# A change to a kernel

A Trainium2 kernel in raw Bass. Each change is traced through the code before it is run; then its result is given, and at the end why.

## The inputs

From the reference program:

~~~python
kernel_name = 'mk_vit_tower_cls_d1_tok_img512_r4_3752cc'
~~~

The reference program's inputs, by name, type and shape:

~~~text
x: float32 [64, 2, 104, 104]
cls_tok: float32 [1, 1, 128]
L0_tok_gamma: float32 [10, 104, 104]
L0_tok_beta: float32 [10, 104, 104]
L0_tok_W: float32 [128, 10, 8, 8]
L0_tok_b: float32 [128]
L0_attn_Wq: float32 [64, 128]
L0_attn_Wk: float32 [64, 128]
L0_attn_Wv: float32 [128, 128]
L0_attn_Wgk1: float32 [16, 128]
L0_attn_Wgk2: float32 [64, 16]
L0_attn_bgk2: float32 [64]
L0_attn_gnorm_w: float32 [32]
L0_attn_Wg: float32 [128, 128]
L0_attn_Wo: float32 [128, 128]
L0_ffn_router_w: float32 [128, 8]
L0_ffn_w1: float32 [8, 128, 512]
L0_ffn_b1: float32 [8, 512]
L0_ffn_w2: float32 [8, 512, 128]
L0_ffn_b2: float32 [8, 128]
L0_ffn_gamma: float32 [8, 128]
L0_ffn_beta: float32 [8, 128]
~~~

## The kernel

This version passes the check below. Parts that the changes do not touch are left out, as marked.

~~~python
from contextlib import ExitStack
import numpy as np
import concourse.bass as bass
from concourse import mybir
DT = mybir.dt
ALU = mybir.AluOpType
ACT = mybir.ActivationFunctionType
AX_X = mybir.AxisListType.X
F32, F16, BF16, I32, U32 = DT.float32, DT.float16, DT.bfloat16, DT.int32, DT.uint32
BATCH, CH, SIDE, PATCH, HALF = 64, 2, 104, 8, 4
GRID = SIDE // PATCH
HGRID = GRID + 1
ROWLEN = PATCH * SIDE
NSHIFT = 5
E_DIM = 128
TOK = GRID * GRID + 1
CHUNK = TOK // 2
NTOK = BATCH * TOK
GROUP = 8
NGROUP = BATCH // GROUP
MROWS, HROWS = GROUP * GRID, GROUP * HGRID
GTOK = GROUP * TOK
PAIRS = BATCH // 2
GPAIRS = GROUP // 2
PT = 2 * TOK
PTILES = -(-PT // 128)
PREST = PT - 128 * (PTILES - 1)
PCOLS = 128 * PTILES
NH, HK, HV = 4, 16, 32
NK = NH * HK
ROWS = 4
NEXP, FF = 8, 512
FC = FF // 128
# ... lines 34 to 41 stand in the diff
REGION = NTOK + SLOT
NTILE = (2 * NTOK + NEXP * (SLOT - 1)) // SLOT
NTILE += NTILE % 2
XW = 130
PAD_ID = 2 * NTOK
LAST_TILE_LAG = 5
NBLOCK = -(-(NTILE + LAST_TILE_LAG) // XBUF)
W_SCALE = 256.0
N_CONCAT = float(CH * NSHIFT * SIDE * SIDE)
EPS_TOK, EPS_LN, EPS_GN, EPS_FFN = 1e-7, 1e-5, 1e-5, 1e-6
def const_layout():
    cols, at = {}, 0
    for name, n in (
# ... lines 55 to 57 left out
        ("tiles_k", 43), ("one_row", 128),
# ... lines 59 to 93 left out
    put("tiles_k")[:] = SLOT * np.arange(43)
    put("one_row")[:] = 1
    return c
def need(eng, sem, value):
    if not isinstance(value, int) or value > 0:
        eng.wait_ge(sem, value)
ARENA_WORDS = 30800
# ... lines 101 to 104 left out
class Chain:
# ... lines 106 to 109 left out
    def link(self, ins):
        self.n += 1
        ins.then_inc(self.sem, 1)
        self.eng.wait_ge(self.sem, self.base + self.n)
    def step(self, ins):
        self.n += 1
        ins.then_inc(self.sem, 1)
# ... lines 117 to 122 left out
def build(nc, a, out_rows):
# ... lines 124 to 126 left out
    y_dram = nc.dram_tensor("y_tokens", (2 * NTOK, E_DIM), F32, kind="Internal").ap()
    with ExitStack() as ctx:
# ... lines 129 to 133 left out
        def con(name, p=128):
            x, y = cols[name]
            return cst[0:p, x:y]
# ... lines 137 to 148 left out
        class Arena:
            def __init__(self, home=arena, at=0, end=ARENA_WORDS):
                self.home, self.at, self.end = home, at, end
            def take(self, *shape, dt=F32):
                n = int(np.prod(shape))
                words = n if dt in (F32, I32, U32) else (n + 1) // 2
                v = self.home[:, self.at:self.at + words]
                self.at += words
                assert self.at <= self.end, self.at
                if dt is not F32:
                    v = v.bitcast(dt)
                if len(shape) > 1:
                    names = " ".join(f"d{i}" for i in range(len(shape)))
                    v = v.rearrange(f"p ({names}) -> p {names}", **{f"d{i}": s for i, s in enumerate(shape)})
                return v
# ... lines 164 to 166 left out
        xm = [A0.take(CH * ROWLEN) for _ in range(2)]
        xh = [A0.take(CH * ROWLEN) for _ in range(2)]
        xmn = [A0.take(GRID, CH * PATCH, PATCH) for _ in range(2)]
        xhn = [A0.take(HGRID, CH * PATCH, PATCH) for _ in range(2)]
# ... lines 171 to 174 left out
        h_words = PAIRS * PTILES * E_DIM
        AP_ = Arena(h[:, :, :, :].rearrange("p a c n -> p (a c n)"), GPAIRS * PTILES * E_DIM, h_words)
        wn = AP_.take(NSHIFT, CH * PATCH * PATCH)
        wn2 = AP_.take(6, E_DIM)
        wgk1 = AP_.take(E_DIM)
        wgk2t = AP_.take(E_DIM)
        bc = AP_.take(E_DIM)
        bet_t, bt_t = AP_.take(NSHIFT, TOK), AP_.take(PCOLS)
        gb = [AP_.take(CH * ROWLEN) for _ in range(2)]
        b1_n = AP_.take(128)
        gbp = [AP_.take(GRID, CH * PATCH, PATCH) for _ in range(2)]
        A1 = Arena()
        xn = A1.take(PTILES, E_DIM)
        xn_t = A1.take(PT)
        e_gk = A1.take(PT)
        e_dk, l_dk, cum, grow = (A1.take(TOK) for _ in range(4))
        def two(*shape, **kw):
            return [A1.take(*shape, **kw) for _ in range(2)]
# ... lines 193 to 195 left out
        val = two(4, E_DIM)
        att = A1.take(NH, 4, CHUNK)
        k_tok = A1.take(128)
        state = A1.take(128)
        o_sq, fac = (A1.take(PT) for _ in range(2))
        o_f = A1.take(PCOLS)
        rs1 = A1.take(PAIRS * PTILES)
        bns2, mv2 = A1.take(PTILES, 6), A1.take(PTILES, 2)
        rs2, rstd2, nb2 = A1.take(PTILES), A1.take(PTILES), A1.take(PTILES)
        row = [A1.take(2, PTILES, XW) for _ in range(ROWS)]
        xn2_t = A1.take(PCOLS)
        lg, mx = A1.take(PTILES, NEXP), A1.take(PTILES, 8)
        mi = A1.take(PTILES, 8, dt=U32)
        ef, oh = A1.take(PTILES, 2), A1.take(PTILES, 2, NEXP)
        om = A1.take(PTILES + 1, NEXP, dt=BF16)
        earlier_tok, same_tile = A1.take(128, dt=BF16), A1.take(128, dt=BF16)
        base, pos, pp = A1.take(NEXP), A1.take(PTILES, NEXP), A1.take(PTILES, 2, NEXP)
        slot_f, dif, edif, den = A1.take(PTILES, 2), A1.take(PTILES), A1.take(PTILES), A1.take(PTILES)
        slot_i = [A1.take(PTILES, 2, dt=I32) for _ in range(ROWS)]
        ids = A1.take(2, PTILES)
        swap = A1.take(PTILES)
        done_f = A1.take(1)
        cnt = A1.take(NEXP)
        cnt_all, pad_f = A1.take(NEXP), A1.take(NEXP)
        pad_i = A1.take(NEXP, dt=I32)
        pad_row = A1.take(2, XW)
        more, ntiles, tile_end, skip = A1.take(NEXP, 43), A1.take(NEXP), A1.take(NEXP), A1.take(NEXP)
        past, skipped, tab_f = A1.take(NEXP), A1.take(NEXP), A1.take(2)
        assert A1.at <= PHASE1_WORDS, A1.at
        A2 = Arena()
        A2.at = PHASE1_WORDS
        b2_all, gam_all, bet_all = (A2.take(NEXP, E_DIM) for _ in range(3))
        w1_hi, w1_lo = A2.take(NEXP, FF, dt=F16), A2.take(NEXP, FF, dt=F16)
        w2_sb = A2.take(NEXP, FC, E_DIM)
        w1_raw = A2.take(NEXP, FF)
        at = A2.at
        A3 = Arena()
        A3.at = at - NEXP * FF
        x_sl = [A3.take(2, XW) for _ in range(XBUF)]
        x_hi, x_lo = [A3.take(SLOT, dt=F16) for _ in range(2)], [A3.take(SLOT, dt=F16) for _ in range(2)]
        hid = [A3.take(FC, SLOT)]
        assert A3.at <= at
# ... lines 238 to 253 stand in the diff
        y_high = A4.take(NSUM * SUM_ROWS, E_DIM)
        assert A4.at <= at - NEXP * FF
        tile_tab = sb("tile_tab", [1, XBUF * NBLOCK + 1], I32)
        expert_tab = sb("expert_tab", [1, NBLOCK, 2 * XBUF], I32)
        b1_t = sb("b1_t", [128, NEXP * FC])
        ps = [ctx.enter_context(nc.psum_tensor(f"ps{i}", [128, 512], F32)) for i in range(8)]
        names = (
            "c_loaded c_rest cleared wn_loaded gam_loaded bet_loaded w_loaded small_loaded xl0 xl1 edge_done dsum_done asum_done "
            "stat_ps var_done h_out h1_stored h1_loaded ln1_stats ln1_rstd xn_ready xnt_ps xnt_sb qk_ps carry_ps g_ps v_ps "
            "l_ready scan_done e_ready g_copied g_ready v_ready qk_ready sc_ps att_ready kt_ps kt_ready "
            "st_ps state_ready o_ps sq_ready ms_ps lms_ready u_ready fac_ready o_ready ao_ps h1_ready "
            "ln2_stats ln2_rstd xn2_ready xn2t_ps xn2t_sb lg_ps om_ready dif_ready edif_ready rk_ps "
            "slots_ready rank_used lg_ready max_ready best_ready pos_ready gate_done row_copied sc0 sc1 sc2 sc3 "
# ... lines 267 to 273 stand in the diff
        S = {n: sem(n) for n in names}
        high_loaded = [sem(f"high_loaded{n}") for n in range(len(HIGH_PARTS))]
        x_loaded = [S["xl0"], S["xl1"]]
        SPARE[:] = [sem("passed")]
# ... lines 278 to 284 stand in the diff
        LOGITS = PCOLS
        RANKS = LOGITS + NEXP * PTILES
        def pairs(eng, chain, base, step):
            for p in range(PAIRS + LAST_LAG):
                def at(lag, work, *args):
                    q = p - lag
                    if 0 <= q < PAIRS:
                        work(q, q % 2, *args)
                chain.start(base)
                step(at)
                base += chain.n
            return base
        STEADY_TILES = range(2 * XBUF, NTILE // XBUF * XBUF)
        def tiles(eng, chain, base, steps, step):
            experts, loads = [], []
            def iteration(i, u, n):
                if n == 0:
                    regs = [eng.alloc_register(name=f"expert_{len(loads)}_{r}") for r in range(2 * XBUF)]
                    loads.append(regs)
                    experts[:] = [bass.RuntimeValue.of_register_unchecked(r, min_val=0, max_val=NEXP - 1) for r in regs]
                    eng.load(regs, expert_tab[0:1, bass.ds(u, 1), :].rearrange("p o e -> p (o e)"))
                def at(lag, work, *args):
                    q = i - lag
                    if not isinstance(q, int) or 0 <= q < NTILE:
                        work(q, (n - lag) % XBUF, u + (n - lag) // XBUF, experts[XBUF + n - lag], *args)
                step(at)
            for i in range(STEADY_TILES.start):
                chain.start(base)
                iteration(i, i // XBUF, i % XBUF)
                base += chain.n
            u0 = STEADY_TILES.start // XBUF
            with eng.Fori(u0, STEADY_TILES.stop // XBUF) as u:
                for n in range(XBUF):
                    chain.start(base + (XBUF * u + (n - XBUF * u0)) * steps)
                    iteration(XBUF * u + n, u, n)
                    assert chain.n == steps, chain.n
            base += steps * len(STEADY_TILES)
            for i in range(STEADY_TILES.stop, NTILE + LAST_TILE_LAG):
                chain.start(base)
                iteration(i, i // XBUF, i % XBUF)
                base += chain.n
            return base
        def pad_experts(eng, experts):
# ... lines 328 to 330 left out
            for r in regs:
                first = bass.RuntimeValue.of_register_unchecked(r, min_val=0, max_val=NEXP * REGION - SLOT)
                eng.dma_start(xs_dram[bass.ds(first, SLOT), :].rearrange("(p s) w -> p (s w)", s=2),
                              pad_row.rearrange("p s w -> p (s w)")).then_inc(S["pad_gone"], 16)
        def expert_sync(sp):
            sp.wait_ge(S["y_full"], PAIRS)
            sp.dma_start(w1_raw, a["L0_ffn_w1"].rearrange("e d f -> d e f")).then_inc(S["w1_loaded"], 16)
            for e in range(NEXP):
                sp.dma_start(w2_sb[:, e], a["L0_ffn_w2"][e].rearrange("(c f) n -> f c n", c=FC)).then_inc(S["fw_loaded"], 16)
            for dst, name in ((b2_all, "L0_ffn_b2"), (gam_all, "L0_ffn_gamma"), (bet_all, "L0_ffn_beta")):
                src = a[name].rearrange("(o e) n -> o e n", o=1).to_broadcast([128, NEXP, E_DIM])
                sp.dma_start(dst, src).then_inc(S["fw_loaded"], 16)
            sp.wait_ge(S["pad_ready"], 2)
            sp.dma_start(xs_dram[NEXP * REGION:NEXP * REGION + SLOT, :].rearrange("(s p) w -> p s w", s=2), pad_row)\
              .then_inc(S["pad_stored"], 16)
            sp.wait_ge(S["pad_stored"], 16)
            with sp.Fori(0, PAIRS) as p:
                sp.wait_ge(S["h1_ready"], p + 1)
                full = 128 * (PTILES - 1)
                sp.dma_start(h1_dram[bass.ds(p * PT, full), :].rearrange("(c r) n -> r c n", r=128),
                             h[:, bass.ds(p, 1), 0:PTILES - 1, :].rearrange("p o c n -> p (o c) n")).then_inc(S["h1_stored"], 16)
                sp.dma_start(h1_dram[bass.ds(p * PT + full, PREST), :],
                             h[0:PREST, bass.ds(p, 1), PTILES - 1, :].rearrange("p o n -> p (o n)")).then_inc(S["h1_stored"], 16)
            pad_experts(sp, range(0, NEXP // 2))
            sp.wait_ge(S["tab_ready"], 1)
            sp.wait_ge(S["w1_split"], NEXP)
            for sc in scattered:
                sp.wait_ge(sc, 32 * PTILES * PAIRS // ROWS)
            sp.wait_ge(S["pad_gone"], 16 * NEXP)
            def load(i, n):
                need(sp, S["y_ready"], i - XBUF + 1)
                r = sp.value_load(tile_tab[0:1, bass.ds(i, 1)], min_val=0, max_val=NEXP * REGION)
                sp.dma_start(x_sl[n], xs_dram[bass.ds(r, SLOT), :].rearrange("(s p) w -> p s w", s=2))\
                  .then_inc(x_sl_loaded[n], 16)
            for n in range(XBUF):
                load(n, n)
            sp.wait_ge(S["h1_stored"], 32 * PAIRS)
            sp.dma_start(h1_rows, h1_dram.rearrange("(p j) n -> p (j n)", p=128)).then_inc(S["h1_loaded"], 16)
            with sp.Fori(1, NTILE // XBUF) as u:
                for n in range(XBUF):
                    load(XBUF * u + n, n)
# ... lines 372 to 384 stand in the diff
        def out_rows_of(c):
            return h1_rows[:, SUM_ROWS * E_DIM * c:SUM_ROWS * E_DIM * (c + 1)].rearrange("p (j n) -> p j n", n=E_DIM)
        def half_rows(eng, g, par, b):
            img = a["x"][bass.ds(g * GROUP + b, 1)]
# ... lines 389 to 391 left out
        def edge_rows(eng, g, par):
            edge = HALF * SIDE
            imgs = a["x"][bass.ds(g * GROUP, GROUP)]
# ... lines 395 to 400 left out
        def _(sp):
            part = cols["causal"][0]
            sp.dma_start(cst[:, 0:part], a["consts"][:, 0:part]).then_inc(S["c_loaded"], 16)
            def main_rows(g, par, b):
                img = a["x"][bass.ds(g * GROUP + b, 1)]
# ... lines 406 to 423 left out
            def load_group(g, par):
                need(sp, S["xmn_done"], g - 1)
                need(sp, S["xhn_done"], g - 1)
# ... lines 427 to 437 left out
        def _(pool):
# ... lines 439 to 449 left out
            def after(name, pair, each=1, part=1):
                if pair < PAIRS:
                    pool.wait_ge(S[name], each * pair + part)
            def scatter(p, n):
# ... lines 454 to 456 left out
                for t in range(PTILES):
                    rows = 128 if t < PTILES - 1 else PREST
                    for k in range(2):
# ... lines 460 to 462 left out
                            after("max_ready", p + 1)
                        elif (t, k) == (1, 1):
                            after("om_ready", p + 1)
                        elif (t, k) == (2, 0):
# ... lines 467 to 474 stand in the diff
            pool.wait_ge(S["base_ready"], 1)
            pool.memset(pad_row[:, :, 0:129], 0.0).then_inc(S["pad_ready"], 1)
            pool.memset(pad_row[:, :, 129:130], float(PAD_ID)).then_inc(S["pad_ready"], 1)
            for p in range(PAIRS):
                scatter(p, p % ROWS)
            pool.wait_ge(S["fw_loaded"], 16 * (NEXP + 3))
            pool.wait_ge(S["pad_gone"], 16 * NEXP)
            def with_bias(i, n, u, e):
                pool.wait_ge(x_sl_loaded[n], 16 * u + 16)
                need(pool, S["t_ready"], i - 1)
                apart(pool)
                b2 = b2_all[:, bass.ds(e, 1), :].to_broadcast([128, 2, E_DIM])
                pool.tensor_tensor(x_b2[n % 2], x_sl[n][:, :, 0:E_DIM], b2, ALU.add).then_inc(S["xb_ready"], 1)
            def scatter_y(i, n, u, e):
                pool.wait_ge(S["y_ready"], i + 1)
# ... lines 490 to 507 stand in the diff
            def patch_transposes(k, flat, done):
                pe.wait_ge(S[flat], 1)
                for j in range(GRID):
                    ins = pe.transpose(ps[2 + 2 * k + j // 7][:, 65 * (j % 7):65 * (j % 7) + 65],
# ... lines 512 to 547 left out
            def transpose_fill(g, par, k):
                if k == 0:
                    pe.wait_ge(S["xmn_done"], g + 1)
                if k == 4:
                    pe.wait_ge(S["xhn_done"], g + 1)
                    pe.wait_ge(S["xen_done"], g + 1)
                need(pe, S["tr_free"], 8 * g + k - 3)
# ... lines 555 to 557 left out
                ins.then_inc(S["tr_full"], 1)
            def y_tiles(g, par, k):
                if k == 0:
                    pe.wait_ge(S["tr_free"], 8 * g + 8)
                for j in range(2 * k, 2 * k + 2):
# ... lines 563 to 572 left out
                    if t == PTILES - 1:
                        ins.then_inc(S["y_full"], 1)
# ... lines 575 to 616 left out
            def front_transpose(p, par):
                if p == 1:
                    pe.wait_ge(S["h_added"], PAIRS)
# ... lines 620 to 693 left out
            def mean_squares(p, par):
                pe.wait_ge(S["sq_ready"], p + 1)
                need(pe, S["h1_ready"], p)
                pe.matmul(ps[5][:, 0:PT], con("meanv"), o_sq, start=True, stop=True).then_inc(S["ms_ps"], 1)
# ... lines 698 to 703 left out
            def route_transpose(p, par):
                pe.wait_ge(S["xn2_ready"], PTILES * p + PTILES)
                need(pe, S["rank_used"], p)
                for t in range(PTILES):
                    ins = pe.transpose(ps[7][:, 128 * t:128 * t + 128], row[p % ROWS][:, 0, t, 0:128], ident)
# ... lines 709 to 742 left out
            for _ in range(7):
                keep_clock(2)
            pairs(pe, Chain(pe, None), 0, iteration)
            pe.wait_ge(S["cnt_ready"], 1)
            pe.matmul(ps[0][:, 0:NEXP], con("one_row", 1), cnt[0:1, :], start=True, stop=True).then_inc(S["cnt_ps"], 1)
# ... lines 748 to 754 stand in the diff
            pe.wait_ge(S["fw_loaded"], 16 * (NEXP + 3))
            copies = []
            def own(e):
                copies.append(pe.alloc_register(name=f"expert_copy_{len(copies)}"))
                pe.reg_mov(copies[-1], e)
                return bass.RuntimeValue.of_register_unchecked(copies[-1], min_val=0, max_val=NEXP - 1)
            def slots_transpose(i, n, u, e):
                pe.wait_ge(x_sl_loaded[n], 16 * u + 16)
                need(pe, S["xlo_ready"], i - 1)
                for k in range(2):
                    ins = pe.transpose(ps[n % 2][:, 128 * k:128 * k + 128], x_sl[n][:, k, 0:E_DIM], ident)
                ins.then_inc(S["xt_ps"], 1)
            def hidden(i, n, u, e):
# ... lines 768 to 770 left out
                need(pe, S["h_ready"], 4 * (i - 2) + 2)
                for c in range(FC):
                    if c == 2:
                        need(pe, S["h_ready"], 4 * (i - 2) + 4)
                    o = ps[2 + 2 * m + c // 2][:, SLOT * (c % 2):SLOT * (c % 2) + SLOT]
                    f = slice(128 * c, 128 * c + 128)
                    hi = w1_hi[:, bass.ds(e, 1), f].rearrange("p o f -> p (o f)")
                    lo = w1_lo[:, bass.ds(e, 1), f].rearrange("p o f -> p (o f)")
                    pe.matmul(o, hi, x_hi[m], start=True, stop=False)
                    pe.matmul(o, hi, x_lo[m], start=False, stop=False)
                    pe.matmul(o, lo, x_hi[m], start=False, stop=True).then_inc(S["h_ps"], 1)
            def second_layer(i, n, u, e):
                m = n % 2
                e = own(e)
                pe.wait_ge(S["h_ready"], 4 * i + 4)
                need(pe, S["t_ready"], i - 1)
                for k in range(2):
                    for c in range(FC):
                        ins = pe.matmul(ps[6 + m][:, 128 * k:128 * k + 128], hid[m][:, c, 128 * k:128 * k + 128],
                                        w2_sb[:, bass.ds(e, 1), c, :].rearrange("p o n -> p (o n)"),
                                        start=c == 0, stop=c == FC - 1)
                ins.then_inc(S["w2_ps"], 1)
# ... lines 793 to 798 left out
        def _(dve):
# ... lines 800 to 854 left out
            def stats_small(g):
# ... lines 856 to 859 left out
                dve.tensor_tensor(st[0:HROWS, 10:12], m[:, :, 1], st[0:HROWS, 8:10], ALU.subtract).then_inc(S["var_done"], 1)
            def shifts(g):
                m = st[0:HROWS, 4:8].rearrange("r (k a) -> r k a", k=2)
                dve.wait_ge(S["rstd0_done"], g + 1)
# ... lines 864 to 866 left out
                dve.scalar_tensor_tensor(st[0:HROWS, 16:18], m[:, :, 0], -1.0, st[0:HROWS, 14:16],
                                         ALU.mult, ALU.mult).then_inc(S["nb_done"], 1)
            def normalise_edges(g, par):
                dve.wait_ge(S["nb_done"], g + 1)
                need(dve, S["tr_full"], 8 * g - 8)
                dve.tensor_scalar(xhn[par][0:HROWS, 0:HGRID:HGRID - 1], xe[0:HROWS], st[0:HROWS, 14:15], st[0:HROWS, 16:17],
                                  ALU.mult, ALU.add).then_inc(S["xen_done"], 1)
            def scale_fill(g, par, k):
                dve.wait_ge(S["tr_full"], 8 * g + k + 1)
# ... lines 876 to 881 left out
                if k < 4:
                    j0, j1 = MAIN_FILLS[k]
                    v = ps[k][:, 0:MROWS * (j1 - j0)].rearrange("p (j b i) -> p b i j", b=GROUP, i=GRID)
                    put(0, j0, j1, v).then_inc(S["tr_free"], 1)
# ... lines 886 to 888 left out
                for s in range(1, NSHIFT):
# ... lines 890 to 893 left out
                    ins.then_inc(S["tr_free"] if s == NSHIFT - 1 else S["dch"], 1)
                    ch.n += s < NSHIFT - 1
            def tokens_out(g, k):
                dve.wait_ge(S["y_full"], GPAIRS * g + k + 1)
                src = ps[TOKEN_BANKS[(GPAIRS * g + k) % len(TOKEN_BANKS)]][:, 0:PCOLS].rearrange("p (t n) -> p t n", t=PTILES)
                hp = h[:, bass.ds(GPAIRS * g + k, 1), :, :].rearrange("p o t n -> p (o t) n")
                dve.tensor_tensor(hp, src, bt[:, :, :], ALU.add).then_inc(S["h_added"], 1)
# ... lines 901 to 963 left out
            dve.scalar_tensor_tensor(nb1[:, :], mv1[:, :, 0], -1.0, rstd1[:, :], ALU.mult, ALU.mult).then_inc(S["nb1_ready"], 1)
            R = slice(0, CHUNK)
            dve.wait_ge(S["c_rest"], 16)
            def ln2_stats(p, par):
                dve.wait_ge(S["h1_ready"], p + 1)
                apart(dve)
                for t in range(PTILES):
                    ch.step(dve.bn_stats(bns2[:, t], h[:, bass.ds(p, 1), t, :].rearrange("p o n -> p (o n)")))
                ch.settle()
                for t in range(PTILES):
                    ins = dve.bn_aggr(mv2[:, t], bns2[:, t])
                    if t < PTILES - 1:
                        ch.step(ins)
                ins.then_inc(S["ln2_stats"], 1)
            def ln2_shift(p, par):
                dve.wait_ge(S["ln2_rstd"], p + 1)
                dve.scalar_tensor_tensor(nb2, mv2[:, :, 0], -1.0, rstd2, ALU.mult, ALU.mult).then_inc(S["nb2_ready"], 1)
            def scan(p, par):
                dve.wait_ge(S["l_ready"], p + 1)
                need(dve, S["e_ready"], 2 * p)
                dve.tensor_tensor_scan(cum, con("reset"), l_dk, 0.0, ALU.mult, ALU.add).then_inc(S["scan_done"], 1)
            def decayed(p, par):
# ... lines 986 to 988 left out
                for n in range(2):
                    dve.scalar_tensor_tensor(qd[par][:, n, :], ps[1][:, TOK:2 * TOK], con("eo")[:, n:n + 1], decay[par],
                                             ALU.mult, ALU.mult).then_inc(S["qk_ready"], 1)
                dve.tensor_tensor(kd[par], ps[1][:, 2 * TOK:3 * TOK], grow, ALU.mult).then_inc(S["qk_ready"], 1)
            def masked(p, par, n):
# ... lines 994 to 998 left out
                mask = con("causal", CHUNK).unsqueeze(1).unsqueeze(1).to_broadcast([CHUNK, 2, 2, CHUNK])
                dve.tensor_tensor(dst, src, mask, ALU.mult).then_inc(S["att_ready"], 1)
            def gated(p, par):
                dve.wait_ge(S["sq_ready"], p + 1)
                need(dve, S["ao_ps"], p)
                dve.tensor_tensor(o_f[:, 0:PT], ps[4][:, 0:PT], gate[par], ALU.mult).then_inc(S["og_ready"], 1)
            def log_factor(p, par):
                dve.wait_ge(S["lms_ready"], p + 1)
                dve.wait_ge(S["g_ready"], p + 1)
                dve.scalar_tensor_tensor(fac, fac, -0.5, l_g[par], ALU.mult, ALU.subtract).then_inc(S["u_ready"], 1)
            def factored(p, par):
                dve.wait_ge(S["fac_ready"], p + 1)
                dve.wait_ge(S["og_ready"], p + 1)
                dve.tensor_tensor(o_f[:, 0:PT], o_f[:, 0:PT], fac, ALU.mult).then_inc(S["o_ready"], 1)
            def residual(p, par):
# ... lines 1014 to 1025 stand in the diff
            def best_logits(p, par):
                dve.wait_ge(S["lg_ready"], p + 1)
                apart(dve)
                for c in range(PTILES):
                    ins = dve.max(mx[:, c], lg[:, c])
                    if c < PTILES - 1:
                        ch.step(ins)
                ins.then_inc(S["max_ready"], 1)
            def best_experts(p, par):
                dve.wait_ge(S["max_ready"], p + 1)
                apart(dve)
                ch.step(dve.max_index(mi[:, 0], mx[:, 0], lg[:, 0]))
                dve.tensor_tensor(dif[:, :], mx[:, :, 1], mx[:, :, 0], ALU.subtract).then_inc(S["dif_ready"], 1)
                for c in range(1, PTILES):
                    ins = dve.max_index(mi[:, c], mx[:, c], lg[:, c])
                    if c < PTILES - 1:
                        ch.step(ins)
                ins.then_inc(S["best_ready"], 1)
            def one_hot(p, par):
                dve.wait_ge(S["best_ready"], p + 1)
                ch.link(dve.tensor_copy(ef[:], mi[:, :, 0:2]))
                ch.step(dve.tensor_tensor(swap[:, :], ef[:, :, 0], ef[:, :, 1], ALU.is_gt))
# ... lines 1048 to 1050 left out
                ch.link(dve.tensor_tensor(oh[:].rearrange("p c k e -> p (c k) e"), ex, ef3, ALU.is_equal))
                dve.tensor_tensor(om[:, 0:PTILES], oh[:, :, 0], oh[:, :, 1], ALU.add).then_inc(S["om_ready"], 1)
            def positions(p, par):
                dve.wait_ge(S["rk_ps"], p + 1)
                dve.wait_ge(S["edif_ready"], p + 1)
                need(dve, scattered[p % ROWS], 32 * PTILES * (p // ROWS))
                b4 = base[:, :].unsqueeze(1).to_broadcast([128, PTILES, NEXP])
                rk = ps[7][:, RANKS:RANKS + NEXP * PTILES].rearrange("p (c e) -> p c e", c=PTILES)
                ch.step(dve.tensor_tensor(pos[:], rk, b4, ALU.add))
                ch.step(dve.tensor_scalar(den[:, :], edif[:, :], 1.0, None, ALU.add))
                dve.scalar_tensor_tensor(row[p % ROWS][:, 0, :, 129], swap[:, :], float(NTOK), ids[:, 0, :],
                                         ALU.mult, ALU.add).then_inc(S["pos_ready"], 1)
            def gates(p, par):
                dve.wait_ge(S["pos_ready"], p + 1)
                p4 = pos[:].unsqueeze(2).to_broadcast([128, PTILES, 2, NEXP])
                ch.step(dve.tensor_tensor(pp[:], oh[:], p4, ALU.mult))
                dve.tensor_tensor(base[:, :], base[:, :], ps[7][:, RANKS + NEXP * PTILES:RANKS + NEXP * (PTILES + 1)], ALU.add).then_inc(S["rank_used"], 1)
                ch.step(dve.reciprocal(row[p % ROWS][:, 0, :, 128], den[:, :]))
                dve.scalar_tensor_tensor(row[p % ROWS][:, 1, :, 129], swap[:, :], -float(NTOK), ids[:, 1, :],
                                         ALU.mult, ALU.add).then_inc(S["gate_done"], 1)
            def place(p, par):
                dve.wait_ge(S["gate_done"], p + 1)
                ch.step(dve.tensor_reduce(slot_f[:], pp[:], AX_X, ALU.add))
                ch.step(dve.tensor_tensor(row[p % ROWS][:, 1, :, 128], row[p % ROWS][:, 0, :, 128], edif[:, :], ALU.mult))
                ch.link(dve.tensor_scalar(ids[:, :, :], ids[:, :, :], float(PT), None, ALU.add))
                dve.tensor_copy(slot_i[p % ROWS][:], slot_f[:]).then_inc(S["slots_ready"], 1)
            def iteration(at):
# ... lines 1078 to 1088 left out
                at(4, best_experts)
                at(3, ln2_shift)
                at(4, one_hot)
                at(2, factored)
                at(1, masked, 2)
# ... lines 1094 to 1100 stand in the diff
            ch.link(dve.memset(o_f[:, PT:PCOLS], 0.0))
            dve.tensor_copy(ids[:, 0, :], con("tokid")).then_inc(S["base_ready"], 1)
            dve.wait_ge(S["base_ready"], 1)
            ch.link(dve.tensor_scalar(ids[:, 1, :], con("tokid"), float(NTOK), None, ALU.add))
            ch.link(dve.tensor_copy(earlier_tok, con("before")))
            ch.link(dve.tensor_copy(same_tile, con("one_row")))
            dbase = pairs(dve, ch, dbase + ch.n, iteration)
            ch.start(dbase)
            dve.tensor_tensor(cnt[:, :], base[:, :], con("region"), ALU.subtract).then_inc(S["cnt_ready"], 1)
            dve.wait_ge(S["cnt_ps"], 1)
            ch.link(dve.tensor_copy(cnt_all, ps[0][:, 0:NEXP]))
            ch.link(dve.tensor_tensor(pad_f[0:1, :], cnt_all[0:1, :], con("region", 1), ALU.add))
            dve.tensor_copy(pad_i[0:1, :], pad_f[0:1, :]).then_inc(S["pad_first"], 1)
            c1 = cnt_all[:, :].unsqueeze(2).to_broadcast([128, NEXP, 43])
            k1 = con("tiles_k").unsqueeze(1).to_broadcast([128, NEXP, 43])
# ... lines 1116 to 1123 stand in the diff
            ch.link(dve.tensor_scalar(past, tile_end[:, :], tile_no, None, ALU.is_le))
            ch.link(dve.tensor_tensor(skipped, past, skip[:, :], ALU.mult))
            ch.link(dve.tensor_reduce(tab_f[:, 0:1], past, AX_X, ALU.add))
            ch.link(dve.tensor_reduce(tab_f[:, 1:2], skipped, AX_X, ALU.add))
            ch.link(dve.scalar_tensor_tensor(tab_f[:, 1:2], tile_no, float(SLOT), tab_f[:, 1:2], ALU.mult, ALU.add))
            ch.link(dve.tensor_scalar(tab_f[:, 1:2], tab_f[:, 1:2], float(NEXP * REGION), None, ALU.min))
            dve.tensor_scalar(tab_f[:, 0:1], tab_f[:, 0:1], float(NEXP - 1), None, ALU.min).then_inc(S["tab_f_ready"], 1)
            ch.link(dve.memset(expert_tab[:, :, :], 0))
            dve.wait_ge(S["tab_ps"], 1)
            by_block = ps[1][0:1, 0:XBUF * NBLOCK].rearrange("p (u n) -> p u n", n=XBUF)
# ... lines 1134 to 1139 stand in the diff
            dve.wait_ge(S["fw_loaded"], 16 * (NEXP + 3))
            def lower_half(i, n, u, e):
                m = n % 2
                dve.wait_ge(S["xhi_ready"], i + 1)
                need(dve, S["h_ps"], 4 * (i - 1))
                dve.tensor_tensor(x_lo[m], ps[m][:, 0:SLOT], x_hi[m], ALU.subtract).then_inc(S["xlo_ready"], 1)
            def sums(i, n, u, e):
                m = n % 2
                dve.wait_ge(S["w2_ps"], i + 1)
                dve.wait_ge(S["xb_ready"], i + 1)
                need(dve, S["norm_ready"], i - 1)
                dve.tensor_tensor(res[m], ps[6 + m][:, 0:SLOT].rearrange("p (k n) -> p k n", k=2), x_b2[m],
                                  ALU.add).then_inc(S["t_ready"], 1)
            def tile_stats(i, n, u, e):
                dve.wait_ge(S["t_ready"], i + 1)
                need(dve, S["rstd3_stats"], i)
                ch.step(dve.bn_stats(bns3[:, 0], res[n % 2][:, 0, :]))
                dve.bn_stats(bns3[:, 1], res[n % 2][:, 1, :]).then_inc(S["bns3_ready"], 1)
            def tile_moments(i, n, u, e):
# ... lines 1159 to 1161 left out
                ch.step(dve.bn_aggr(mv3[:, 0], bns3[:, 0]))
                dve.bn_aggr(mv3[:, 1], bns3[:, 1]).then_inc(S["rstd3_stats"], 1)
            def gated_rstd(i, n, u, e):
                dve.wait_ge(S["rstd3_ready"], i + 1)
                dve.tensor_tensor(rg3, rstd3, x_sl[n][:, :, E_DIM], ALU.mult).then_inc(S["gate_ready"], 1)
            def tile_norm(i, n, u, e):
                dve.wait_ge(S["gate_ready"], i + 1)
                need(dve, S["scl_ready"], i)
                for k in range(2):
                    ins = dve.tensor_scalar(nrm[:, k, :], res[n % 2][:, k, :], mv3[:, k, 0:1], rg3[:, k:k + 1],
                                            ALU.subtract, ALU.mult)
                    if k == 0:
                        ch.step(ins)
                ins.then_inc(S["norm_ready"], 1)
            def scaled(i, n, u, e):
                dve.wait_ge(S["norm_ready"], i + 1)
                need(dve, S["y_ready"], i)
                gm = gam_all[:, bass.ds(e, 1), :].to_broadcast([128, 2, E_DIM])
                dve.tensor_tensor(scl, nrm, gm, ALU.mult).then_inc(S["scl_ready"], 1)
# ... lines 1181 to 1191 stand in the diff
                ins.then_inc(S["y_ready"], 1)
            def tile_iteration(at):
                at(0, lower_half)
                at(4, tile_norm)
                at(3, tile_stats)
                at(4, scaled)
                at(3, tile_moments)
                at(4, shifted)
                at(2, sums)
                at(3, gated_rstd)
# ... lines 1202 to 1214 stand in the diff
                high = y_high[:, SUM_ROWS * c:SUM_ROWS * c + SUM_ROWS]
                dve.tensor_tensor(out_rows_of(c), out_rows_of(c), high, ALU.add).then_inc(S["sum_ready"], 1)
        @block.scalar
        def _(act):
            act.preload_act_table_set("natural_log_exp_and_others")
# ... lines 1220 to 1241 left out
            def rstd(g, base):
                act.wait_ge(S["var_done"], g + 1)
                need(act, S["xmn_done"], g)
                need(act, S["xhn_done"], g)
# ... lines 1246 to 1248 left out
                act.activation(st[0:HROWS, 14:16], st[0:HROWS, 12:14], ACT.Exp, scale=-0.5).then_inc(S["rstd0_done"], 1)
            def normalise(g, par):
                act.wait_ge(S["nb_done"], g + 1)
                need(act, S["tr_full"], 8 * g - 12)
                act.activation(xmn[par][0:MROWS], xm[par][0:MROWS, :].rearrange("r (cp j q) -> r j cp q", j=GRID, q=PATCH),
                               ACT.Identity, bias=st[0:MROWS, 17:18], scale=st[0:MROWS, 15:16]).then_inc(S["xmn_done"], 1)
                need(act, S["tr_full"], 8 * g - 8)
                mid = xh[par][0:HROWS, :].rearrange("r (cp w) -> r cp w", w=SIDE)[:, :, HALF:SIDE - HALF]
                act.activation(xhn[par][0:HROWS, 1:GRID], mid.rearrange("r cp (n q) -> r n cp q", q=PATCH), ACT.Identity, bias=st[0:HROWS, 16:17],
                               scale=st[0:HROWS, 14:15]).then_inc(S["xhn_done"], 1)
# ... lines 1259 to 1272 left out
            def normalised(p, dst, rstd, nb, first, done):
                for t in range(PTILES):
                    tile = bass.ds(first + t, 1)
                    act.activation(dst(t), h[:, bass.ds(p, 1), t, :].rearrange("p o n -> p (o n)"), ACT.Identity,
                                   bias=nb[:, tile], scale=rstd[:, tile]).then_inc(S[done], 1)
            def copied(ready, value, dst, src, done):
                act.wait_ge(S[ready], value)
                act.activation(dst, src, ACT.Copy).then_inc(S[done], 1)
# ... lines 1281 to 1283 left out
            def ln2_rstd(p, par):
                act.wait_ge(S["ln2_stats"], p + 1)
                ach.link(act.activation(rs2, mv2[:, :, 1], ACT.Ln, bias=eps[:, 1:2]))
                act.activation(rstd2, rs2, ACT.Exp, scale=-0.5).then_inc(S["ln2_rstd"], 1)
            def ln2(p, par):
                need(act, scattered[p % ROWS], 32 * PTILES * (p // ROWS))
                act.wait_ge(S["nb2_ready"], p + 1)
                normalised(p, lambda t: row[p % ROWS][:, 0, t, 0:128], rstd2, nb2, 0, "xn2_ready")
            def second_rows(p, par):
                act.wait_ge(S["xn2_ready"], PTILES * p + PTILES)
                act.activation(row[p % ROWS][:, 1, :, 0:128], row[p % ROWS][:, 0, :, 0:128], ACT.Copy).then_inc(S["row_copied"], 1)
# ... lines 1295 to 1300 left out
            def log_decay(p, par):
                act.wait_ge(S["qk_ps"], p + 1)
                need(act, S["scan_done"], p)
                ach.link(act.activation(e_dk, ps[1][:, 0:TOK], ACT.Exp, bias=nbgk[:, 0:1], scale=-1.0))
                act.activation(l_dk, e_dk, ACT.Ln, bias=eps[:, 4:5]).then_inc(S["l_ready"], 1)
            def decays(p, par):
# ... lines 1307 to 1309 left out
                act.activation(decay[par], cum, ACT.Exp, scale=eps[:, 5:6]).then_inc(S["e_ready"], 1)
                act.activation(grow, cum, ACT.Exp, scale=eps[:, 6:7]).then_inc(S["e_ready"], 1)
# ... lines 1312 to 1314 left out
            def log_gate(p, par):
                act.wait_ge(S["g_copied"], p + 1)
                need(act, S["u_ready"], p - 1)
                ach.link(act.activation(e_gk, gate[par], ACT.Exp, scale=-1.0))
# ... lines 1319 to 1325 left out
            def state_out(p, par):
                act.wait_ge(S["st_ps"], p + 1)
                need(act, S["o_ps"], p)
                act.activation(state, ps[6][:, 128:256], ACT.Identity, scale=decay[par][:, CHUNK - 1:CHUNK])\
# ... lines 1330 to 1334 left out
            def log_mean_squares(p, par):
                act.wait_ge(S["ms_ps"], p + 1)
                need(act, S["o_ready"], p)
                act.activation(fac, ps[5][:, 0:PT], ACT.Ln, bias=eps[:, 2:3]).then_inc(S["lms_ready"], 1)
# ... lines 1339 to 1350 stand in the diff
            def iteration(at):
                at(0, ln1)
                at(1, values_out)
                at(5, second_rows)
# ... lines 1355 to 1361 left out
                at(0, gate_out)
                at(2, factors)
                at(0, log_decay)
                at(4, gate_ratio)
# ... lines 1366 to 1378 stand in the diff
            act.wait_ge(S["w1_split"], NEXP)
            def upper_half(i, n, u, e):
                m = n % 2
                act.wait_ge(S["xt_ps"], i + 1)
                need(act, S["h_ps"], 4 * (i - 1))
                act.activation(x_hi[m], ps[m][:, 0:SLOT], ACT.Copy).then_inc(S["xhi_ready"], 1)
            def relu(i, n, u, e, chunks):
                m = n % 2
                if 0 in chunks:
                    need(act, S["w2_ps"], i - 1)
                for c in chunks:
                    act.wait_ge(S["h_ps"], 4 * i + c + 2 - c % 2)
                    act.activation(hid[m][:, c, :], ps[2 + 2 * m + c // 2][:, SLOT * (c % 2):SLOT * (c % 2) + SLOT],
                                   ACT.Relu, bias=b1_t[:, bass.ds(e * FC + c, 1)], scale=1.0 / W_SCALE)\
                       .then_inc(S["h_ready"], 1)
            def tile_rstd(i, n, u, e):
                act.wait_ge(S["rstd3_stats"], i + 1)
                need(act, S["gate_ready"], i)
                ach.link(act.activation(ln3, mv3[:, :, 1], ACT.Ln, bias=eps[:, 3:4]))
                act.activation(rstd3, ln3, ACT.Exp, scale=-0.5).then_inc(S["rstd3_ready"], 1)
# ... lines 1399 to 1404 left out
            for c in range(NSUM):
                act.wait_ge(S["sum_ready"], c + 1)
                part = slice(SUM_ROWS * E_DIM * c, SUM_ROWS * E_DIM * (c + 1))
                act.dma_start(out_part[:, part], h1_rows[:, part]).then_inc(S["h_out"], 16)
            act.wait_ge(S["h_out"], 16 * NSUM)
# ... lines 1410 to 1430 left out
~~~

## The check

Each version is built for the chip and then run in the instruction-level simulator with its race detector on. The run must end, and the outputs must be finite and agree with the reference within bounds. A version can fail by a data race, a semaphore race, a deadlock, NaN or inf, wrong values, a read of memory that it has not written, or a refusal by the build. The simulator fills memory that was never written with NaN and refuses most reads of bytes that still belong to an earlier tile.

## Change 1, to the kernel above

~~~diff
--- before.py
+++ after.py
@@ -34,8 +34,8 @@
 PART_ROWS = NTOK // 128
 SUM_ROWS = 5
 NSUM = PART_ROWS // SUM_ROWS
-POOL_SUMS = 6
-HIGH_PARTS = ((0, 1), (1, 5), (5, 9), (9, 13), (13, NSUM))
+HIGH_PARTS = ((0, 2), (2, 7), (7, NSUM))
+YBUF = 4
 SPACER = 256
 XBUF = 8
 SLOT = 256
@@ -238,16 +238,19 @@
         A3.at = at
         hid.append(A3.take(FC, SLOT))
         assert A3.at <= ARENA_WORDS - SPACER
+        A5 = Arena()
+        A5.at = A3.at
         A3.at = 0
         x_b2 = [A3.take(2, E_DIM) for _ in range(2)]
         res = [A3.take(2, E_DIM) for _ in range(2)]
         nrm, scl = A3.take(2, E_DIM), A3.take(2, E_DIM)
-        y_sl = [A3.take(2, E_DIM) for _ in range(2)]
+        y_sl = [A3.take(2, E_DIM) for _ in range(2)] + [A5.take(2, E_DIM) for _ in range(YBUF - 2)]
         bns3, mv3, ln3, rstd3, rg3 = (A3.take(2, 6), A3.take(2, 2), A3.take(2), A3.take(2), A3.take(2))
-        y_id = [A3.take(2, dt=I32) for _ in range(2)]
+        y_id = [A3.take(2, dt=I32) for _ in range(YBUF)]
         y_low = [A3.take(SUM_ROWS, E_DIM) for _ in range(NSUM)]
         h1_rows = h[:, :, :, :].rearrange("p a c n -> p (a c n)")[:, 0:PART_ROWS * E_DIM]
         spacer = arena[0:1, ARENA_WORDS - SPACER:ARENA_WORDS]
+        assert A5.at <= ARENA_WORDS - SPACER
         assert A3.at <= PHASE1_WORDS, (A3.at, PHASE1_WORDS)
         A4 = Arena()
         A4.at = PHASE1_WORDS
@@ -267,7 +270,7 @@
             "base_ready og_ready nb1_ready nb2_ready w1_loaded fw_loaded w1_upper w1_split "
             "cnt_ready cnt_ps tab_f_ready tab_ps pad_first pad_ready tab_ready pad_gone pad_stored xs0 "
             "xs1 xs2 xs3 xs4 xs5 xs6 xs7 norm_ready scl_ready gate_ready bns3_ready xt_ps xhi_ready xlo_ready "
-            "h_ps h_ready w2_ps xb_ready t_ready rstd3_stats rstd3_ready y_ready yg0 yg1 low_loaded low_ready pool_low sum_ready rstd0_done nb_done xmn_done xhn_done tr_full tr_free y_full "
+            "h_ps h_ready w2_ps xb_ready t_ready rstd3_stats rstd3_ready y_ready yg0 yg1 yg2 yg3 low_loaded low_ready sum_ready rstd0_done nb_done xmn_done xhn_done tr_full tr_free y_full "
             "spaced h_added dch ach xen_done wn_ps wt_ready gam_flat gam_ps gam_ready bet_flat bet_ps bet_ready "
             "w_ps gk2_ready gk_ps w_ready bt_ps bt_copied bt_turned bt_ready "
         ).split()
@@ -278,7 +281,7 @@
         block = ctx.enter_context(nc.Block())
         x_sl_loaded = [S[f"xs{n}"] for n in range(XBUF)]
         scattered = [S[f"sc{n}"] for n in range(ROWS)]
-        y_gone = [S["yg0"], S["yg1"]]
+        y_gone = [S[f"yg{n}"] for n in range(YBUF)]
         TOKEN_BANKS = (4, 5, 7)
         CLEAR_ST, CLEAR_XH0, CLEAR_XE, CLEAR_XH1, CLEAR_BET, CLEAR_ALL = 1, 2, 3, 4, 6, 10
         LAST_LAG = 5
@@ -372,13 +375,14 @@
             for i in range(NTILE // XBUF * XBUF, NTILE):
                 load(i, i % XBUF)
             y_half = y_dram.rearrange("(k p j) n -> k p j n", k=2, p=128)
-            low_done = sp.value_load(tile_tab[0:1, XBUF * NBLOCK:XBUF * NBLOCK + 1], min_val=16, max_val=16 * NTILE)
+            low_done = sp.value_load(tile_tab[0:1, XBUF * NBLOCK:XBUF * NBLOCK + 1], min_val=32, max_val=32 * (NTILE // YBUF))
             for gone in y_gone:
                 sp.wait_ge(gone, low_done)
             for c in range(NSUM):
+                sp.wait_ge(S["y_ready"], NTILE - XBUF + 2 + c // 3)
                 sp.dma_start(y_low[c], y_half[0, :, SUM_ROWS * c:SUM_ROWS * c + SUM_ROWS]).then_inc(S["low_loaded"], 16)
             for gone in y_gone:
-                sp.wait_ge(gone, 32 * (NTILE // 2))
+                sp.wait_ge(gone, 32 * (NTILE // YBUF))
             for part, (c0, c1) in enumerate(HIGH_PARTS):
                 some = slice(SUM_ROWS * c0, SUM_ROWS * c1)
                 sp.dma_start(y_high[:, some], y_half[1, :, some]).then_inc(high_loaded[part], 16)
@@ -467,8 +471,9 @@
                             after("att_ready", p + 4, 4, 4)
                         elif (t, k) == (2, 1):
                             after("gate_done", p + 1)
-                        pool.memset(spacer, 0.0).then_inc(S["spaced"], 1)
-                        pool.wait_ge(S["spaced"], 2 * (PTILES * p + t) + k + 1)
+                        if p < PAIRS - 4:
+                            pool.memset(spacer, 0.0).then_inc(S["spaced"], 1)
+                            pool.wait_ge(S["spaced"], 2 * (PTILES * p + t) + k + 1)
                         pool.indirect_dma_start(
                             xs_dram, bass.IndirectOffsetOnAxis(ap=slot_i[n][0:rows, t, k:k + 1], axis=0),
                             row[n][0:rows, k, t, :], None).then_inc(scattered[n], 16)
@@ -490,18 +495,14 @@
                 apart(pool)
                 for k in range(2):
                     pool.indirect_dma_start(
-                        y_dram, bass.IndirectOffsetOnAxis(ap=y_id[n % 2][:, k:k + 1], axis=0),
-                        y_sl[n % 2][:, k, :], None, bounds_check=2 * NTOK - 1, oob_is_err=False,
-                    ).then_inc(y_gone[n % 2], 16)
+                        y_dram, bass.IndirectOffsetOnAxis(ap=y_id[n % YBUF][:, k:k + 1], axis=0),
+                        y_sl[n % YBUF][:, k, :], None, bounds_check=2 * NTOK - 1, oob_is_err=False,
+                    ).then_inc(y_gone[n % YBUF], 16)
             def tile_iteration(at):
                 at(2, with_bias)
                 at(5, scatter_y)
             pool.wait_ge(S["tab_ready"], 1)
             tiles(pool, Chain(pool, None), 0, 0, tile_iteration)
-            pool.wait_ge(S["h1_loaded"], 16)
-            pool.wait_ge(S["low_loaded"], 16 * NSUM)
-            for c in range(NSUM - POOL_SUMS, NSUM):
-                pool.tensor_tensor(out_rows_of(c), out_rows_of(c), y_low[c], ALU.add).then_inc(S["pool_low"], 1)
         @block.tensor
         def _(pe):
             pe.wait_ge(S["c_loaded"], 16)
@@ -748,7 +749,8 @@
             pe.wait_ge(S["tab_f_ready"], 1)
             pe.transpose(ps[1][0:1, 0:128], tab_f[:, 0:1], ident)
             pe.transpose(ps[1][0:1, 128:256], tab_f[:, 1:2], ident).then_inc(S["tab_ps"], 1)
-            for _ in range(8):
+            pe.wait_ge(scattered[(PAIRS - 2) % ROWS], 32 * PTILES * ((PAIRS - 2) // ROWS + 1))
+            for _ in range(9):
                 keep_clock(0)
             pe.wait_ge(S["tab_ready"], 1)
             pe.wait_ge(S["w1_split"], NEXP)
@@ -1014,12 +1016,11 @@
                 dve.wait_ge(S["ao_ps"], p + 1)
                 hp = h[:, bass.ds(p, 1), :, :].rearrange("p o c n -> p (o c n)")
                 dve.tensor_tensor(hp, hp, ps[5][:, 0:PCOLS], ALU.add).then_inc(S["h1_ready"], 1)
-            def lower_weights(p, par):
-                if p < NEXP // 2:
-                    for e in (2 * p, 2 * p + 1):
-                        dve.wait_ge(S["w1_upper"], e + 1)
-                        dve.scalar_tensor_tensor(w1_lo[:, e], w1_raw[:, e], W_SCALE, w1_hi[:, e],
-                                                 ALU.mult, ALU.subtract).then_inc(S["w1_split"], 1)
+            def lower_weights():
+                for e in range(NEXP):
+                    dve.wait_ge(S["w1_upper"], e + 1)
+                    dve.scalar_tensor_tensor(w1_lo[:, e], w1_raw[:, e], W_SCALE, w1_hi[:, e],
+                                             ALU.mult, ALU.subtract).then_inc(S["w1_split"], 1)
             def logits_out(p, par):
                 dve.wait_ge(S["lg_ps"], p + 1)
                 dve.tensor_copy(lg[:], ps[7][:, LOGITS:RANKS].rearrange("p (c e) -> p c e", c=PTILES)).then_inc(S["lg_ready"], 1)
@@ -1094,7 +1095,6 @@
                 at(1, masked, 3)
                 at(0, scan)
                 at(4, positions)
-                at(3, lower_weights)
             ch.start(dbase)
             ch.link(dve.tensor_copy(base[:, :], con("region")))
             ch.link(dve.memset(om[:, PTILES:PTILES + 1], 0.0))
@@ -1116,8 +1116,8 @@
             ch.link(dve.tensor_tensor(more, c1, k1, ALU.is_gt))
             ch.link(dve.tensor_reduce(ntiles[:, :], more, AX_X, ALU.add))
             ch.link(dve.tensor_tensor_scan(tile_end[:, :], con("one_row")[:, 0:NEXP], ntiles[:, :], 0.0, ALU.mult, ALU.add))
-            ch.link(dve.tensor_scalar(done_f[0:1, :], tile_end[0:1, NEXP - 2:NEXP - 1], 16.0, 16.0, ALU.mult, ALU.add))
-            ch.link(dve.tensor_scalar(done_f[0:1, :], done_f[0:1, :], float(16 * NTILE), None, ALU.min))
+            ch.link(dve.tensor_scalar(done_f[0:1, :], tile_end[0:1, NEXP - 2:NEXP - 1], 32.0 / YBUF, 32.0 - 32.0 / YBUF, ALU.mult, ALU.add))
+            ch.link(dve.tensor_scalar(done_f[0:1, :], done_f[0:1, :], float(32 * (NTILE // YBUF)), None, ALU.min))
             ch.link(dve.tensor_copy(tile_tab[0:1, XBUF * NBLOCK:XBUF * NBLOCK + 1], done_f[0:1, :]))
             ch.link(dve.tensor_scalar(skip[:, :], ntiles[:, :], -float(SLOT), float(REGION), ALU.mult, ALU.add))
             tile_no = con("slotid")[:, 0:1]
@@ -1134,6 +1134,7 @@
             ch.link(dve.tensor_copy(expert_tab[:, :, XBUF:2 * XBUF], by_block))
             ch.link(dve.tensor_copy(expert_tab[:, 1:NBLOCK, 0:XBUF], by_block[:, 0:NBLOCK - 1, :]))
             dve.tensor_copy(tile_tab[:, 0:XBUF * NBLOCK], ps[1][0:1, 128:128 + XBUF * NBLOCK]).then_inc(S["tab_ready"], 1)
+            lower_weights()
             dbase += ch.n
             dve.wait_ge(S["tab_ready"], 1)
             dve.wait_ge(S["pad_gone"], 16 * NEXP)
@@ -1181,11 +1182,11 @@
             def shifted(i, n, u, e):
                 g = x_sl[n][:, :, E_DIM]
                 dve.wait_ge(S["scl_ready"], i + 1)
-                need(dve, y_gone[n % 2], 32 * (XBUF // 2 * u + n // 2))
-                ch.step(dve.tensor_copy(y_id[n % 2], x_sl[n][:, :, E_DIM + 1]))
+                need(dve, y_gone[n % YBUF], 32 * (XBUF // YBUF * u + n // YBUF))
+                ch.step(dve.tensor_copy(y_id[n % YBUF], x_sl[n][:, :, E_DIM + 1]))
                 be = bet_all[:, bass.ds(e, 1), :].rearrange("p o n -> p (o n)")
                 for k in range(2):
-                    ins = dve.scalar_tensor_tensor(y_sl[n % 2][:, k, :], be, g[:, k:k + 1], scl[:, k, :],
+                    ins = dve.scalar_tensor_tensor(y_sl[n % YBUF][:, k, :], be, g[:, k:k + 1], scl[:, k, :],
                                                    ALU.mult, ALU.add)
                     if k == 0:
                         ch.step(ins)
@@ -1202,13 +1203,10 @@
             dbase = tiles(dve, ch, dbase, DVE_TILE, tile_iteration)
             dve.wait_ge(S["h1_loaded"], 16)
             dve.wait_ge(S["low_loaded"], 16 * NSUM)
-            for c in range(NSUM - POOL_SUMS):
+            for c in range(NSUM):
                 dve.tensor_tensor(out_rows_of(c), out_rows_of(c), y_low[c], ALU.add).then_inc(S["low_ready"], 1)
             for c in range(NSUM):
-                if c < NSUM - POOL_SUMS:
-                    dve.wait_ge(S["low_ready"], c + 1)
-                else:
-                    dve.wait_ge(S["pool_low"], c - (NSUM - POOL_SUMS) + 1)
+                dve.wait_ge(S["low_ready"], c + 1)
                 for part, (c0, c1) in enumerate(HIGH_PARTS):
                     if c == c0:
                         dve.wait_ge(high_loaded[part], 16)
@@ -1339,12 +1337,10 @@
             def factors(p, par):
                 act.wait_ge(S["u_ready"], p + 1)
                 act.activation(fac, fac, ACT.Exp).then_inc(S["fac_ready"], 1)
-            def upper_weights(p, par):
-                if p < NEXP // 2:
-                    if p == 0:
-                        act.wait_ge(S["w1_loaded"], 16)
-                    for e in (2 * p, 2 * p + 1):
-                        act.activation(w1_hi[:, e], w1_raw[:, e], ACT.Copy, scale=W_SCALE).then_inc(S["w1_upper"], 1)
+            def upper_weights():
+                act.wait_ge(S["w1_loaded"], 16)
+                for e in range(NEXP):
+                    act.activation(w1_hi[:, e], w1_raw[:, e], ACT.Copy, scale=W_SCALE).then_inc(S["w1_upper"], 1)
             def gate_ratio(p, par):
                 act.wait_ge(S["dif_ready"], p + 1)
                 act.activation(edif[:, :], dif[:, :], ACT.Exp).then_inc(S["edif_ready"], 1)
@@ -1366,13 +1362,13 @@
                 at(1, state_out)
                 at(3, ln2)
                 at(0, decays)
-                at(2, upper_weights)
             act.wait_ge(S["ln1_stats"], PAIRS)
             ach.start(3 * NGROUP)
             ach.link(act.activation(rs1, mv1[:, :, 1], ACT.Ln, bias=eps[:, 1:2]))
             act.activation(rstd1[:, :], rs1, ACT.Exp, scale=-0.5).then_inc(S["ln1_rstd"], 1)
             act.wait_ge(S["nb1_ready"], 1)
             abase = pairs(act, ach, 3 * NGROUP + ach.n, iteration)
+            upper_weights()
             act.wait_ge(S["pad_ready"], 2)
             pad_experts(act, range(NEXP // 2, NEXP))
             act.wait_ge(S["tab_ready"], 1)
~~~

### Trace

1. The diff in order, without judgement.
 - Constants: `POOL_SUMS` goes, `HIGH_PARTS` has 3 parts, `YBUF = 4`.
 - Arena: `y_sl` 2 and 3 lie in a new `A5` behind `hid[1]`; `y_id` has 4 entries, so `y_low` moves 4 words.
 - Semaphores: `yg2`, `yg3` are added, `pool_low` is removed, `y_gone` has 4.
 - Sync: new limits on `low_done`, a `y_ready` wait per `y_low` load, a new final count.
 - Pool: spacer memset only for `p < PAIRS - 4`; `scatter_y` uses `n % YBUF`; the low sums go.
 - PE: a `scattered` wait and 9 `keep_clock` calls.
 - DVE: `lower_weights` after `tab_ready`, new `done_f`, `shifted` on 4 slots, all 17 low sums.
 - ACT: `upper_weights` after the pairs.

2. Constants: TOK = 170, NTOK = 10880, PT = 340, PTILES = 3, PAIRS = 32. NTILE = (21760 + 8·255)//256 = 92, already even. NBLOCK = ceil(97/8) = 13. PART_ROWS = 85, NSUM = 17. 92/4 = 23 uses per y slot, without remainder.

3. Does `shifted` reuse a y slot too early? The line is `need(dve, y_gone[n % YBUF], 32 * (XBUF // YBUF * u + n // YBUF))`. Tile 8u+n has had (8u+n)//4 = 2u + n//4 earlier users of its slot, each with two DMAs of 16. Tile 0: value 0, no wait, first use. Tile 4: 32. Tile 45 (u=5, n=5, slot 1): 32·11 = 352, for tiles 1, 5, …, 41. Tile 91 (u=11, n=3): 32·22 = 704. The Trainium skill's DMA page says that only the full count means landed data. Here the count covers every earlier user, and no later user has been issued, so nothing else can fill it. `scatter_y` waits `y_ready` i+1 and takes the same `n % YBUF` for `y_id`, `y_sl` and the semaphore.

4. Is `low_done` large enough? `swap` orders the two experts, so low-half rows sit only in tiles of experts 0 to 6, T = `tile_end[NEXP-2]`. The value is min(8T + 24, 736). A slot holds at most ceil(T/4) low tiles. T=4m gives 32m+24 against 32m needed; T=4m+1 gives 32m+32 against 32m+32; 4m+2 gives 32m+40; 4m+3 gives 32m+48. All suffice. T=91 gives 752, clamped to 736 = 32·23, exactly what is needed. Each slot reaches 736, since padded tiles also issue both DMAs.

5. Can values such as 32m+8 or 32m+24 be met by the wrong increments? Slot use m+1 starts only after `shifted` has seen 32(m+1), so the count below that multiple is always complete. Anything between multiples can come from either of one tile's two DMAs, but nothing depends on which of them it was; the order that matters is the lower multiple. The earlier formula 16T+16 gave 32m+16 for even T, a wait of the same kind. A strict semaphore check here is a small remaining doubt. `value_load` limits 32..736 hold for any T ≥ 1, and 8T+24 is exact in fp32.

6. The added `sp.wait_ge(S["y_ready"], NTILE - XBUF + 2 + c // 3)` asks 86 for c=0, 88 for c=8 and 91 for c=16. DVE reaches 92. All `load` calls are issued before this point, so DVE needs nothing more from Sync and no cycle forms.

7. Space and overlap. With P = `PHASE1_WORDS`: the `A2` tiles take 3·1024 + 2·2048 + 4096 + 4096 = 15360 words, so `at` = P+15360. `x_sl` begins at P+11264, `hid[1]` ends at P+16384, `A5` ends at P+16896. The assert requires P ≤ 13648. The low region needs 2048 + 22 + 8 + 10880 = 12958 ≤ P. The value of P is in a line left out; the visible `A1` takes sum to 10158 words before the omitted ones, so the window is plausible but not proved. `y_high` is 10880 words from P, below `x_sl`, and never touches `A5`.

8. Who owned the `A5` bytes before? Any earlier tenant belongs to the front phase; DVE first writes them in `shifted`, behind `tab_ready`, `pad_gone` and the tile chain. DVE writes both halves of each slot before `y_ready`, so Pool reads no unwritten word. The 4-word move of `y_low` stays over phase-1 tiles whose scatters, pads and table reads Sync has already waited for.

9. The weights. ACT runs `upper_weights` after its pairs, waiting `w1_loaded`, which Sync issued after `y_full`; no later ACT work feeds it. DVE publishes `tab_ready`, then waits `w1_upper` 1..8 and adds `w1_split` 1..8. Sync waits `w1_split` 8 before filling `x_sl` over `w1_raw`; PE and ACT wait 8 too. ACT next does `pad_experts`, needing `pad_ready` and the earlier `pad_first`; only afterwards DVE needs `pad_gone`. Does this circle close? No: each step points to earlier work. Neither function uses `ch` or `ach`, so chain counts and `DVE_TILE` stay.

10. The Pool spacer. For p=0 the waits run 1..6; for p=27 the last is 2·(81+2)+1+1 = 168, with 168 increments made. For p=28..31 neither increment nor wait exists. The spacer writes only scratch words. Slot reuse is guarded by `scattered[p % ROWS]` at 96·(p//4) on DVE and ACT, independent of the spacer. The data waits before the first DMA are in lines left out, which the diff does not touch.

11. PE wait: index 30 % 4 = 2, value 96·(30//4 + 1) = 768. Pairs 2, 6, …, 30 are 8 users, 8·96 = 768, so it is reached exactly. Pool's scatters need DVE and ACT pair work already issued, not PE work behind this wait. The extra `keep_clock(0)` has its body left out; if it targets `ps[0]`, that bank's last reader, `cnt_all`, precedes `tab_f_ready`.

12. The ending. DVE adds c=0..16 into `out_rows_of(c)` with `low_ready` 1..17, then waits c+1 before the high sum: the same-engine read-after-write has its semaphore. High waits occur at c = 0, 2, 7, matching the parts, which cover 0..17. Sync loads `y_high` only after all four counts reach 736, past all weight and bias reads. The removed Pool waits on `h1_loaded` and `low_loaded` remain on DVE.

13. Weighing. No certain fault was found. The riskiest new access is the `y_low` read of `y_dram` under `low_done`, closed by 8T + 24 ≥ 32·ceil(T/4) up to the clamp. Remaining doubts are the omitted P and the fractional semaphore value. The forecast is a pass.

Verdict before the run: it passes the check (chance of passing: 80 in 100).

### Result

The version failed with a semaphore race.

~~~text
SemaphoreRace: SP (I-775) waits for semaphore $211 yg0 >= 656, which can be met by Pool (I-2407) (incremented it to 656) and also by Pool (I-2410) (incremented it to 672): on hardware the wait may pass after either.
~~~

## Why change 1 failed

Another version passed the same check. Against the failing version:

~~~diff
--- before.py
+++ after.py
@@ -214,7 +214,7 @@
         slot_i = [A1.take(PTILES, 2, dt=I32) for _ in range(ROWS)]
         ids = A1.take(2, PTILES)
         swap = A1.take(PTILES)
-        done_f = A1.take(1)
+        done_f, done_k = A1.take(1), A1.take(43)
         cnt = A1.take(NEXP)
         cnt_all, pad_f = A1.take(NEXP), A1.take(NEXP)
         pad_i = A1.take(NEXP, dt=I32)
@@ -270,7 +270,7 @@
             "base_ready og_ready nb1_ready nb2_ready w1_loaded fw_loaded w1_upper w1_split "
             "cnt_ready cnt_ps tab_f_ready tab_ps pad_first pad_ready tab_ready pad_gone pad_stored xs0 "
             "xs1 xs2 xs3 xs4 xs5 xs6 xs7 norm_ready scl_ready gate_ready bns3_ready xt_ps xhi_ready xlo_ready "
-            "h_ps h_ready w2_ps xb_ready t_ready rstd3_stats rstd3_ready y_ready yg0 yg1 yg2 yg3 low_loaded low_ready sum_ready rstd0_done nb_done xmn_done xhn_done tr_full tr_free y_full "
+            "h_ps h_ready w2_ps xb_ready t_ready rstd3_stats rstd3_ready y_ready yg0 yg1 yg2 yg3 low_loaded low_known low_ready sum_ready rstd0_done nb_done xmn_done xhn_done tr_full tr_free y_full "
             "spaced h_added dch ach xen_done wn_ps wt_ready gam_flat gam_ps gam_ready bet_flat bet_ps bet_ready "
             "w_ps gk2_ready gk_ps w_ready bt_ps bt_copied bt_turned bt_ready "
         ).split()
@@ -375,6 +375,7 @@
             for i in range(NTILE // XBUF * XBUF, NTILE):
                 load(i, i % XBUF)
             y_half = y_dram.rearrange("(k p j) n -> k p j n", k=2, p=128)
+            sp.wait_ge(S["low_known"], 1)
             low_done = sp.value_load(tile_tab[0:1, XBUF * NBLOCK:XBUF * NBLOCK + 1], min_val=32, max_val=32 * (NTILE // YBUF))
             for gone in y_gone:
                 sp.wait_ge(gone, low_done)
@@ -1116,9 +1117,6 @@
             ch.link(dve.tensor_tensor(more, c1, k1, ALU.is_gt))
             ch.link(dve.tensor_reduce(ntiles[:, :], more, AX_X, ALU.add))
             ch.link(dve.tensor_tensor_scan(tile_end[:, :], con("one_row")[:, 0:NEXP], ntiles[:, :], 0.0, ALU.mult, ALU.add))
-            ch.link(dve.tensor_scalar(done_f[0:1, :], tile_end[0:1, NEXP - 2:NEXP - 1], 32.0 / YBUF, 32.0 - 32.0 / YBUF, ALU.mult, ALU.add))
-            ch.link(dve.tensor_scalar(done_f[0:1, :], done_f[0:1, :], float(32 * (NTILE // YBUF)), None, ALU.min))
-            ch.link(dve.tensor_copy(tile_tab[0:1, XBUF * NBLOCK:XBUF * NBLOCK + 1], done_f[0:1, :]))
             ch.link(dve.tensor_scalar(skip[:, :], ntiles[:, :], -float(SLOT), float(REGION), ALU.mult, ALU.add))
             tile_no = con("slotid")[:, 0:1]
             ch.link(dve.tensor_scalar(past, tile_end[:, :], tile_no, None, ALU.is_le))
@@ -1135,6 +1133,11 @@
             ch.link(dve.tensor_copy(expert_tab[:, 1:NBLOCK, 0:XBUF], by_block[:, 0:NBLOCK - 1, :]))
             dve.tensor_copy(tile_tab[:, 0:XBUF * NBLOCK], ps[1][0:1, 128:128 + XBUF * NBLOCK]).then_inc(S["tab_ready"], 1)
             lower_weights()
+            ch.link(dve.tensor_scalar(done_f[0:1, :], tile_end[0:1, NEXP - 2:NEXP - 1], float(SLOT // YBUF), None, ALU.mult))
+            ch.link(dve.tensor_scalar(done_k[0:1, :], con("tiles_k", 1), done_f[0:1, 0:1], None, ALU.is_lt))
+            ch.link(dve.tensor_reduce(done_f[0:1, :], done_k[0:1, :], AX_X, ALU.add))
+            ch.link(dve.tensor_scalar(done_f[0:1, :], done_f[0:1, :], 32.0, None, ALU.mult))
+            dve.tensor_copy(tile_tab[0:1, XBUF * NBLOCK:XBUF * NBLOCK + 1], done_f[0:1, :]).then_inc(S["low_known"], 1)
             dbase += ch.n
             dve.wait_ge(S["tab_ready"], 1)
             dve.wait_ge(S["pad_gone"], 16 * NEXP)
~~~

Pool issues two unordered DMAs per tile, each `.then_inc(y_gone[n % YBUF], 16)`, so a slot's semaphore rises by 32 per tile. Only multiples of 32 name a finished tile, because the next user of the slot waits for that multiple in `shifted`. The new limit is 8T + 24, with T from `tile_end[0:1, NEXP - 2:NEXP - 1]`. 656 gives T = 79 and lies at 20·32 + 16, inside the slot's 21st tile. That tile's two increments, to 656 and to 672, are unordered, so either can meet the wait. The deciding rule is the message's: a wait must not be satisfiable by an increment that it did not count and that is ordered neither after the wait nor after the increments it counted. The DMA page supports it, since an intermediate count does not say which bytes landed.

The repair's last hunk counts `tiles_k` entries 256k below 64T, giving ceil(79/4) = 20, times 32 = 640. The old arithmetic is removed. Because the word is now written after `tab_ready`, `low_known` orders the table read; `done_k` holds the comparison.

Only the checker objects, by the code. The low tiles 0 to 78 need at most 640 on any slot, and the 21st user is issued only after 640. A count of 656 therefore implies that the needed rows landed. A chip was not run.

The trace in hindsight. Step 5 failed. It saw that values between multiples "can come from either of one tile's two DMAs" and closed because "the order that matters is the lower multiple". That argument shows the data is safe, but the check also fails a wait that different increments, with no order between them, can meet, as here. Step 4's own list decided the matter: T = 4m, 4m+2 and 4m+3 give 32m+24, 32m+40 and 32m+48, none a multiple of 32 unless clamped. Only T = 4m+1 or the clamp is a whole number of tiles, and T = 79 is 4·19 + 3, which gives 656.

Step 5 also took 16T + 16 for even T, "a wait of the same kind", as a precedent without asking whether T is even on these inputs. For odd T it is a multiple of 32; at T = 79 it is 1280 = 40·32, which protected the passing kernel on these inputs. For even T it would also stop mid-tile (not run). The final step wrongly left this as a minor doubt about a "fractional semaphore value".

To carry over. When a change alters the slot count behind a computed wait on a semaphore that two unordered DMAs per tile increment, check that every reachable limit is a whole number of tiles' increments, not merely large enough. A sufficient but mid-tile value can be harmless to the data and still fail as a semaphore race.
